# Adaptive-layer-norm block: attention with relative bias, then block-quantised gated feed-forward

A Trainium2 kernel in raw Bass, and a series of changes to it. Each change is traced through the code, then its result is given.

The kernel normalises and modulates `X`, splits queries and keys into three bf16 parts in DRAM scratch, runs attention with an additive position bias, and then applies a block-quantised feed-forward. In the attention part each of `N = H * B` items has `NC` steps of `CH` = 512 queries; at the length used, L = 2048, `NC` and `NQ` are 4. The sync engine loads items into two slots of `q_st`, `k_st` and `v_st`; the tensor engine computes the scores for the row maxima two steps ahead (`max_tile`), then logits, values and output rows; ScalarE takes exponentials, VectorE reduces maxima, builds the shift and normalises, and GPSIMD adds the gated result to `X`. Most buffer hand-overs are ordered by counting semaphores that start at `START` = 2, with `ready(i)` = i + 3, `free1(i)` = i + 2 and `free2(i)` = i + 1. `p_misc` is one PSUM bank that holds both `p_out` and the shift transpose `p_sh`.

## The inputs

The reference program's inputs, by name, type and shape:

~~~text
L0_attn_x: float32 [4, 2048, 256]
L0_attn_w_in: float32 [768, 256]
L0_attn_kernel_offsets: float32 [16, 16]
L0_attn_kernel_amplitudes: float32 [16, 16]
L0_attn_kernel_sharpness: float32 [16, 16]
L0_ffn_w_gate: float32 [704, 256]
L0_ffn_w_up: float32 [704, 256]
L0_ffn_w_down: float32 [256, 704]
L0_c: float32 [4, 256]
L0_wmod: float32 [256, 1536]
~~~

## The kernel

This version passes the check below. Parts that the changes do not touch are left out, as marked.

~~~python
import concourse.bass as bass
from concourse import mybir
from contextlib import ExitStack
P = 128
HD = 16
BLOCK = 16
VW = 32
CH = 512
PARTS = 3
Q_PARTS = (0, 0, 1, 1, 0, 2)
K_PARTS = (0, 1, 0, 1, 2, 0)
STACK = len(Q_PARTS) * HD
SHIFT_ROWS = 2
LO_SCALE = 2.0 ** 11
def adaln_block_kernel(nc, x_in, w_in, offs, amps, sharp, w_gate, w_up, w_down, c_in, wmod, out):
    fp32, bf16, fp16, i32 = mybir.dt.float32, mybir.dt.bfloat16, mybir.dt.float16, mybir.dt.int32
    ALU, ACT, AX = mybir.AluOpType, mybir.ActivationFunctionType, mybir.AxisListType
    B, L, D = x_in.shape
    H, KG = offs.shape
    FF = w_gate.shape[0]
    NT = L // P
    NC = L // CH
    TPC = CH // P
    T = B * NT
    FC = D // P
    N = H * B
    G2 = 2 * L
    GW = G2 // P
    TW = G2 - P
    FT = (FF + P - 1) // P
    FTAIL = FF - (FT - 1) * P
    HALF = min(FF // 2, CH)
    HW = L // 2
    HB = HW // CH
    EPS = 1e-5
    q_scr = nc.dram_tensor("q_scr", [B, PARTS, D, L], bf16, kind="Internal")
    k_scr = nc.dram_tensor("k_scr", [B, PARTS, D, L], bf16, kind="Internal")
    v_scr = nc.dram_tensor("v_scr", [B, NT, P, D], fp32, kind="Internal")
    g_scr = nc.dram_tensor("g_scr", [2, H, G2], fp16, kind="Internal")
    nc.disable_value_cache = True
    ctx = ExitStack()
    with ctx:
        def sem(name):
            return ctx.enter_context(nc.semaphore(name))
        def held(stack):
            return lambda name, shape, dt: stack.enter_context(nc.sbuf_tensor(name, shape, dt))
        def psum(stack):
            return lambda name, shape, dt: stack.enter_context(nc.psum_tensor(name, shape, dt))
        START = 2
        ready = lambda i: i + START + 1
        free2 = lambda i: i + START - 1
        free1 = lambda i: i + START
        def chain(eng, done, base):
            count = [0]
            def link(ins):
                count[0] += 1
                ins.then_inc(done, 1)
                eng.wait_ge(done, base + count[0])
                return count[0]
            return link
        keep = held(ctx)
        X = keep("X", [P, T, D], fp32)
        ident = keep("ident", [P, P], fp32)
        mod_row = keep("mod_row", [P, 4, B, D], fp32)
        GA, SB, CB, GB = range(4)
        ln_stat = keep("ln_stat", [P, T, 6], fp32)
        ln_tmp = keep("ln_tmp", [P, 5, T], fp32)
        rstd = keep("rstd", [P, T], fp32)
        nmr = keep("nmr", [P, T], fp32)
        wguT = keep("wguT", [P, FC, 2 * FF], fp32)
        wdT = keep("wdT", [P, FT, D], fp32)
        def ln_statistics(dve, link, s_var, s_sqrt, turn):
            even, odd = ln_stat[:, :, 0:3], ln_stat[:, :, 3:6]
            msum, mdif, sq, m2, var = (ln_tmp[:, k, :] for k in range(5))
            link(nc.vector.tensor_tensor(msum, even[:, :, 1], odd[:, :, 1], ALU.add))
            link(nc.vector.tensor_tensor(m2, even[:, :, 2], odd[:, :, 2], ALU.add))
            link(nc.vector.tensor_tensor(mdif, even[:, :, 1], odd[:, :, 1], ALU.subtract))
            link(nc.vector.tensor_tensor(sq, mdif, mdif, ALU.mult))
            link(nc.vector.tensor_scalar(m2, m2, 1.0 / D, EPS, ALU.mult, ALU.add))
# ... lines 80 to 85 left out
        def quantise(link, src, dst, absmax, inv, xn, tmp):
            nb = src.shape[1] // BLOCK
            blocks = lambda ap: ap.rearrange("p (n k) -> p n k", k=BLOCK)
            wide = lambda ap: ap.unsqueeze(2).broadcast_to((P, nb, BLOCK))
            link(nc.vector.tensor_reduce(absmax, blocks(src), AX.X, ALU.max, apply_absolute_value=True))
            link(nc.vector.tensor_scalar(absmax, absmax, 1.0 / 6.0, 1e-12, ALU.mult, ALU.max))
            link(nc.vector.reciprocal(inv, absmax))
            link(nc.vector.tensor_tensor(blocks(xn), blocks(src), wide(inv), ALU.mult))
            link(nc.vector.tensor_single_scalar(tmp.bitcast(i32), xn.bitcast(i32), 0x7F800000, ALU.bitwise_and))
            link(nc.vector.tensor_scalar(tmp, tmp, 1.0, 1.5 * 2.0 ** 22, ALU.max, ALU.mult))
            link(nc.vector.tensor_tensor(xn, xn, tmp, ALU.add))
            link(nc.vector.tensor_tensor(xn, xn, tmp, ALU.subtract))
            link(nc.vector.tensor_tensor(blocks(dst), blocks(xn), wide(absmax), ALU.mult))
        with ExitStack() as st:
# ... lines 100 to 111 left out
            s_small = sem("s_small")
            s_consts = sem("s_consts")
            s_pool1 = sem("s_pool1")
            s_dve1 = sem("s_dve1")
            s_silu = sem("s_silu")
            s_rep = sem("s_rep")
            s_modp = sem("s_modp")
            s_modr = sem("s_modr")
            s_grel = sem("s_grel")
            s_gexp = sem("s_gexp")
            s_gout = sem("s_gout")
            s_var = sem("s_var")
            s_sqrt = sem("s_sqrt")
            s_wt = sem("s_wt")
            s_wte = sem("s_wte")
            s_gst = sem("s_gst")
            s_fz = sem("s_fz")
            s_fdve = sem("s_fdve")
            s_ft = sem("s_ft")
            s_fte = sem("s_fte")
            s_fload = sem("s_fload")
            s_fq = sem("s_fq")
            with ExitStack() as st1:
                sb1, ps1 = held(st1), psum(st1)
                NG = H * KG
                rel_i = sb1("rel_i", [P, GW], i32)
                rel = sb1("rel", [P, GW], fp32)
                par = sb1("par", [P, 3, NG], fp32)
                bump = sb1("bump", [P, NG, GW], fp32)
                bump2 = sb1("bump2", [P, NG, GW], fp32)
                gval = sb1("gval", [P, H, GW], fp32)
# ... lines 143 to 146 left out
                with nc.Block() as block:
                    @block.sync
                    def _(sp):
                        with sp.Fori(0, B) as b:
                            for q in range(NC):
                                sp.dma_start(X[:, bass.ds(b * NT + q * TPC, TPC), :],
                                             x_in[bass.ds(b, 1), q * CH:(q + 1) * CH, :].rearrange(
                                                 "a (t p) d -> p (a t) d", p=P)).then_inc(s_xin, 16)
# ... lines 155 to 175 left out
                    def _(pool):
                        nc.gpsimd.memset(ident[:], 0.0)
                        nc.gpsimd.memset(revid[:], 0.0)
                        nc.gpsimd.iota(rel_i[:], pattern=[[1, GW]], base=-(L - 1), channel_multiplier=GW).then_inc(s_pool1, 1)
                        pool.wait_ge(s_pool1, 1)
                        nc.gpsimd.affine_select(out=ident[:], in_=ident[:], compare_op=ALU.not_equal, fill=1.0,
                                                base=0, pattern=[[-1, P]], channel_multiplier=1)
                        nc.gpsimd.affine_select(out=revid[:], in_=revid[:], compare_op=ALU.not_equal, fill=1.0,
                                                base=-(P - 1), pattern=[[1, P]], channel_multiplier=1).then_inc(s_consts, 1)
                    @block.vector
                    def _(dve):
# ... lines 187 to 205 left out
                        for b in range(B):
                            for slot, (piece, fix) in enumerate(((2, "gain"), (3, "as is"), (4, "one more"), (5, "gain"))):
                                dve.wait_ge(s_modp, k + 1)
                                src, dst = pm[k % 2][:, 0, 0:D], mod_row[:, slot, b, :]
# ... lines 210 to 268 left out
                with nc.Block() as block:
                    @block.sync
                    def _(sp):
                        for part in range(2):
                            sp.dma_start(g_scr[part].rearrange("h (p w) -> p h w", w=GW),
                                         gpart[:, part]).then_inc(s_gst, 16)
                        sp.wait_ge(s_gst, 32)
            with ExitStack() as st1:
                sb1, ps1 = held(st1), psum(st1)
                FR = 2 * FT * D + FC * FF
                DN = 2 * FT * D
# ... lines 280 to 296 left out
                with nc.Block() as block:
                    @block.sync
                    def _(sp):
                        sp.wait_ge(s_fz, 1)
                        for which, w in enumerate((w_gate, w_up)):
                            at = which * FT * D
                            full = FT - 1 if FTAIL < P else FT
                            sp.dma_start(f_raw[:, at:at + full * D].rearrange("p (t d) -> p t d", d=D),
                                         w[0:full * P, :].rearrange("(t p) d -> p t d", p=P)).then_inc(s_fload, 16)
                            if FTAIL < P:
                                sp.dma_start(f_raw[0:FTAIL, at + full * D:at + FT * D], w[full * P:FF, :]).then_inc(s_fload, 16)
                        sp.dma_start(f_raw[:, DN:].rearrange("p (t d) -> p t d", d=FF),
                                     w_down.rearrange("(t p) d -> p t d", p=P)).then_inc(s_fload, 16)
                    @block.vector
                    def _(dve):
                        link = chain(dve, s_fdve, 0)
                        nc.vector.memset(f_raw[:], 0.0).then_inc(s_fz, 1)
                        dve.wait_ge(s_fload, 16 * (5 if FTAIL < P else 3))
                        quantise(link, f_raw[:], f_q[:], f_max[:], f_inv[:], f_xn[:], f_tmp[:])
                        dve.sem_inc(s_fq, 1)
                    @block.tensor
                    def _(pe):
                        pe.wait_ge(s_fq, 1)
                        for k, job in enumerate(jobs):
                            if k >= 2:
                                pe.wait_ge(s_fte, k - 1)
                            for f, (src, rows, cols, dst) in enumerate(job):
                                last = nc.tensor.transpose(pf[k % 2][0:cols, f, 0:rows], src, ident[0:rows, 0:rows])
                            last.then_inc(s_ft, 1)
                    @block.scalar
                    def _(act):
                        for k, job in enumerate(jobs):
                            act.wait_ge(s_ft, k + 1)
                            for f, (src, rows, cols, dst) in enumerate(job):
                                last = nc.scalar.copy(dst, pf[k % 2][0:cols, f, 0:rows])
                            last.then_inc(s_fte, 1)
            with ExitStack() as st1:
# ... lines 334 to 342 left out
                NU = 2 * FC
# ... lines 344 to 347 left out
                with nc.Block() as block:
# ... lines 349 to 371 left out
                    def _(pe):
                        pe.sem_inc(s_tp, START)
                        pe.sem_inc(s_v, START)
                        with pe.Fori(0, B) as b:
                            for q in range(NC):
                                g, u = b * NC + q, q % 2
                                pe.wait_ge(s_hn, g + 1)
                                pe.wait_ge(s_hT, free1(g))
                                for k in range(TPC):
                                    for f in range(FC):
# ... lines 382 to 387 left out
                                for m in range(NU):
# ... lines 389 to 394 left out
                                    last.then_inc(s_qk, 1)
                                pe.wait_ge(s_vsb, free1(g))
                                for k in range(TPC):
                                    for f in range(FC):
# ... lines 399 to 402 left out
                    def _(act):
                        act.sem_inc(s_hT, START)
                        act.sem_inc(s_vsb, START)
                        for i in range(2):
                            act.sem_inc(s_part[i], 16)
                            act.sem_inc(s_vst[i], 16)
                        with act.Fori(0, B) as b:
                            for q in range(NC):
# ... lines 411 to 419 left out
                                for m in range(NU):
# ... lines 421 to 423 left out
                                    nc.scalar.mul(part[:, m % 2, 0, :], pqk[m % 2][:, :],
                                                  HD ** -0.5 if m < FC else 1.0).then_inc(s_hi, 1)
                                    act.wait_ge(s_rest, ready(i))
                                    nc.scalar.copy(part[:, m % 2, 1, :], rest[:, m % 2, :]).then_inc(s_mid, 1)
# ... lines 428 to 431 left out
                    def _(sp):
                        with sp.Fori(0, B) as b:
                            for q in range(NC):
                                g, u = b * NC + q, q % 2
                                rq = NC - 1 - q
                                for m in range(NU):
                                    scr, at = (q_scr, q) if m < FC else (k_scr, rq)
                                    sp.wait_ge(s_lo, g * NU + m + 1)
                                    f = m % FC
# ... lines 441 to 448 left out
        LEAD = 2
        QUAD = 4
        NQ = NT // QUAD
        TPQ = TPC // NQ if TPC >= NQ else 1
        STEPS = N * NC
        with ExitStack() as st:
# ... lines 455 to 464 left out
            row_max = sb("row_max", [P, 2, TPC], fp32)
            shift = sb("shift", [P, 2, SHIFT_ROWS, TPC], bf16)
            shiftT = sb("shiftT", [SHIFT_ROWS * TPC, 2, P], bf16)
            den = sb("den", [P, 2, TPC], fp32)
            o_n = sb("o_n", [P, 2, TPC, HD], fp32)
            o_g = sb("o_g", [P, 2, TPC, HD], fp32)
            ident_bf = sb("ident_bf", [P, P], bf16)
            ident16 = sb("ident16", [P, 2, P], fp16)
            fold = sb("fold", [P, VW], fp32)
            p_max = ps("p_max", [P, 2, HW], fp32)
            p_log = [ps(f"p_log{i}", [P, CH], fp32) for i in range(2)]
            p_acc = ps("p_acc", [P, CH], fp32)
            p_misc = ps("p_misc", [P, CH], fp32)
            p_out = p_misc[:, 0:TPC * VW].rearrange("p (t w) -> p t w", w=VW)
            p_sh = p_misc[0:SHIFT_ROWS * TPC, CH // 2:CH // 2 + P // 2].bitcast(bf16)
            s_setup, s_setdve = sem("s_setup"), sem("s_setdve")
            s_tab = sem("s_tab")
            s_stack = [sem(f"s_stack{i}") for i in range(2)]
            s_mx, s_ttr, s_sh, s_shp, s_shT = (sem(n) for n in ("s_mx", "s_ttr", "s_sh", "s_shp", "s_shT"))
            s_shrow = [sem(f"s_shrow{i}") for i in range(2)]
            s_adve, s_den, s_maxtab, s_turn = sem("s_adve"), sem("s_den"), sem("s_maxtab"), sem("s_turn")
            s_log, s_exp, s_pv, s_acc, s_po, s_on, s_xg, s_xup = (
                sem(n) for n in ("s_log", "s_exp", "s_pv", "s_acc", "s_po", "s_on", "s_xg", "s_xup"))
            LOADS = len(Q_PARTS) + len(K_PARTS) + 1
            with nc.Block() as block:
                @block.vector
                def _(dve):
                    link = chain(dve, s_setdve, 0)
                    nc.vector.tensor_copy(ident_bf[:], ident[:])
                    nc.vector.tensor_copy(ident16[:, 0], ident[:])
                    nc.vector.tensor_single_scalar(ident16[:, 1], ident[:], 1.0 / LO_SCALE, ALU.mult)
                    link(nc.vector.tensor_tensor(fold[:], ident[:, 0:VW], ident[:, VW:2 * VW], ALU.add))
                    link(nc.vector.tensor_tensor(fold[:], fold[:], ident[:, 2 * VW:3 * VW], ALU.add))
                    link(nc.vector.tensor_tensor(fold[:], fold[:], ident[:, 3 * VW:4 * VW], ALU.add))
                @block.gpsimd
                def _(pool):
                    nc.gpsimd.memset(v_st[:, :, :, HD:], 0.0).then_inc(s_setup, 1)
                    pool.wait_ge(s_setup, 1)
                    nc.gpsimd.memset(v_st[:, :, :, HD:HD + 1], 1.0).then_inc(s_setup, 1)
                    pool.wait_ge(s_setup, 2)
                    nc.gpsimd.memset(k_st[STACK:STACK + SHIFT_ROWS, :, :], 1.0)
            with nc.Block() as block:
                @block.sync
                def _(sp):
                    def load_tables(h):
                        for part_no in range(2):
                            sp.dma_start(bias_tab[:, h % 2, part_no, :] if isinstance(h, int) else
                                         bias_tab[:, bass.ds(h % 2, 1), part_no, :].rearrange("p a y -> p (a y)"),
                                         bass.AP(g_scr, (part_no * H + h) * G2, [[1, P], [1, TW]])).then_inc(s_tab, 16)
                    def load_item(h, b, u):
                        for scr, rows, order in ((q_scr, q_st, Q_PARTS), (k_scr, k_st, K_PARTS)):
                            for blk, pt_no in enumerate(order):
                                sp.dma_start(rows[blk * HD:(blk + 1) * HD, u, :],
                                             scr[b, pt_no, bass.ds(h * HD, HD), :]).then_inc(s_stack[u], 16)
                        sp.dma_start(v_st[:, u, :, 0:HD], v_scr[b, :, :, bass.ds(h * HD, HD)].rearrange(
                            "t p d -> p t d")).then_inc(s_stack[u], 16)
                    def store_shift(i, pr, u, c):
                        sp.wait_ge(s_shT, ready(i))
                        for r in range(SHIFT_ROWS):
                            sp.dma_start(q_st[STACK + r:STACK + r + 1, u, c * CH:(c + 1) * CH].rearrange(
                                "a (t p) -> a t p", p=P), shiftT[r * TPC:(r + 1) * TPC, pr, :]).then_inc(s_shrow[pr], 16)
                    def head(h, last):
                        for b in range(B):
                            for c in range(NC):
                                i = (h * B + b) * NC + c
                                if not (last and b == B - 1 and c == NC - 1):
                                    nb = b + (c + 1) // NC
                                    store_shift(i + 1, (c + 1) % 2, nb % 2, (c + 1) % NC)
                            if not (last and b + 2 >= B):
                                sp.wait_ge(s_log, ready((h * B + b + 1) * NC * NT - 1))
                                sp.wait_ge(s_pv, ready((h * B + b + 1) * NC * NQ - 1))
                                load_item(h + (b + 2) // B, (b + 2) % B, b % 2)
                    load_tables(0)
                    load_item(0, 0, 0)
                    load_item(0, 1, 1)
                    for pr in range(2):
                        sp.sem_inc(s_shrow[pr], 16 * SHIFT_ROWS)
                    store_shift(0, 0, 0, 0)
                    load_tables(1)
# ... lines 544 to 546 left out
                    head(H - 2, False)
                    head(H - 1, True)
                @block.tensor
                def _(pe):
                    def max_tile(i, u, c, k):
                        rows = q_st[0:STACK, u, c * CH + k * P:c * CH + (k + 1) * P]
                        for hf in range(2):
                            n = (i * TPC + k) * 2 + hf
                            pe.wait_ge(s_ttr, free2(n))
                            for x in range(HB):
                                at = hf * HW + x * CH
                                last = nc.tensor.matmul(p_max[:, hf, x * CH:(x + 1) * CH], rows,
                                                        k_st[0:STACK, u, at:at + CH], start=True, stop=True)
                            last.then_inc(s_mx, 1)
                    def max_loads(turn, u):
                        pe.wait_ge(s_stack[u], 16 * LOADS * (turn + 1))
                    def shift_rows(i, pr, begins):
                        pe.wait_ge(s_sh, ready(i))
                        if not begins:
                            pe.wait_ge(s_on, free1(i - 2))
                        pe.wait_ge(s_shT, free1(i))
                        nc.tensor.transpose(p_sh, shift[:, pr, :, :].rearrange(
                            "p r t -> p (r t)"), ident_bf[:]).then_inc(s_shp, 1)
                    def logits_quad(i, u, c, j, hs):
                        for kt in range(j * QUAD, (j + 1) * QUAD):
                            n = i * NT + kt
                            bank = p_log[kt % 2][:, :]
                            pe.wait_ge(s_exp, free2(n))
                            nc.tensor.matmul(bank, k_st[0:STACK + SHIFT_ROWS, u, kt * P:(kt + 1) * P],
                                             q_st[0:STACK + SHIFT_ROWS, u, c * CH:(c + 1) * CH], start=True, stop=False)
                            y = kt * P + c * CH
                            for part_no in range(2):
                                tab = bias_tab[:, bass.ds(hs, 1), part_no, y:y + CH].rearrange("p a y -> p (a y)")
                                last = nc.tensor.matmul(bank, ident16[:, part_no], tab, start=False, stop=part_no == 1)
                            last.then_inc(s_log, 1)
                    def values_quad(i, u, j):
                        n = i * NQ + j
                        pe.wait_ge(s_exp, ready(n * QUAD + QUAD - 1))
                        if j == 0:
                            pe.wait_ge(s_acc, free1(i))
                        for g in range(QUAD):
                            kt = j * QUAD + g
                            last = nc.tensor.matmul(p_acc[g * VW:(g + 1) * VW, :], v_st[:, u, kt, :], probs[:, kt % (2 * QUAD), :],
                                                    start=(j == 0), stop=(j == NQ - 1), tile_position=(0, g * VW))
                        last.then_inc(s_pv, 1)
                    def out_rows(i, pr):
                        pe.wait_ge(s_acc, ready(i))
                        pe.wait_ge(s_on, free1(i))
                        for k in range(TPC):
                            last = nc.tensor.matmul(p_out[:, k, :], accT[:, pr, k * P:(k + 1) * P], fold[:], start=True, stop=True)
                        last.then_inc(s_po, 1)
                    def pair(np_, kind):
                        for u in range(2):
                            n = np_ * 2 + u
                            hs = (np_ // (B // 2)) % 2
                            for c in range(NC):
                                i = n * NC + c
                                begins = kind == "first" and u == 0 and c == 0
                                more = kind != "last" or u * NC + c < 2 * NC - LEAD
                                follows = kind != "last" or u * NC + c < 2 * NC - 1
                                mc, ahead = (c + LEAD) % NC, (c + LEAD) // NC
                                mu = (u + ahead) % 2
                                pe.wait_ge(s_shrow[c % 2], 16 * SHIFT_ROWS * (n * (NC // 2) + c // 2 + 2))
                                for j in range(NQ):
                                    logits_quad(i, u, c, j, hs)
                                    if j > 0:
                                        values_quad(i, u, j - 1)
                                    elif not begins:
                                        values_quad(i - 1, u if c else 1 - u, NQ - 1)
                                    if j == 1:
                                        if follows:
                                            shift_rows(i + 1, (c + 1) % 2, begins)
                                        if not begins:
                                            out_rows(i - 1, (c + 1) % 2)
                                    if more:
                                        if j == 0 and mc == 0:
                                            max_loads(np_ + (u + ahead) // 2, mu)
                                        for k in range(j * TPQ, (j + 1) * TPQ):
                                            max_tile(i + LEAD, mu, mc, k)
                    for s in (s_mx, s_shp, s_log, s_pv, s_po):
                        pe.sem_inc(s, START)
                    max_loads(0, 0)
                    for k in range(TPC):
                        max_tile(0, 0, 0, k)
                    shift_rows(0, 0, True)
                    for k in range(TPC):
                        max_tile(1, 0, 1, k)
                    pair(0, "first")
                    with pe.Fori(1, N // 2 - 1) as np_:
                        pair(np_, "middle")
                    pair(N // 2 - 1, "last")
                    values_quad(STEPS - 1, 1, NQ - 1)
                    out_rows(STEPS - 1, (NC - 1) % 2)
                @block.scalar
                def _(act):
                    def exp_quad(i, j):
                        act.wait_ge(s_pv, free2(i * NQ + j))
                        for kt in range(j * QUAD, (j + 1) * QUAD):
                            act.wait_ge(s_log, ready(i * NT + kt))
                            nc.scalar.activation(probs[:, kt % (2 * QUAD), :], p_log[kt % 2][:, :], ACT.Exp).then_inc(s_exp, 1)
                    def copy_acc(i, pr):
                        act.wait_ge(s_pv, ready(i * NQ + NQ - 1))
                        act.wait_ge(s_po, free2(i))
                        nc.scalar.copy(accT[:, pr, :], p_acc[:, :]).then_inc(s_acc, 1)
                    def pair(np_, kind):
                        for u in range(2):
                            for c in range(NC):
                                i = (np_ * 2 + u) * NC + c
                                begins = kind == "first" and u == 0 and c == 0
                                for j in range(NQ):
                                    exp_quad(i, j)
                                    if j == 0 and not begins:
                                        copy_acc(i - 1, (c + 1) % 2)
                    for s in (s_exp, s_acc):
                        act.sem_inc(s, START)
                    pair(0, "first")
                    with act.Fori(1, N // 2 - 1) as np_:
                        pair(np_, "middle")
                    pair(N // 2 - 1, "last")
                    copy_acc(STEPS - 1, (NC - 1) % 2)
                @block.vector
                def _(dve):
                    def row_tiles(i, pr, c, ks):
                        for k in ks:
                            for hf in range(2):
                                n = (i * TPC + k) * 2 + hf
                                at = c * CH + k * P + hf * HW
                                dve.wait_ge(s_mx, ready(n))
                                dve.wait_ge(s_ttr, free2(n))
                                dve.sem_inc(s_turn, 1)
                                nc.vector.tensor_tensor_reduce(
                                    out=half_out[:, hf, :], in0=p_max[:, hf, :], in1=max_tab[:, at:at + HW], scale=1.0,
                                    scalar=-3.0e38, op0=ALU.add, op1=ALU.max,
                                    accum_out=half_max[:, pr, k, hf:hf + 1]).then_inc(s_ttr, 1)
                    def shift_parts(i, pr, base):
                        link = chain(dve, s_adve, base)
                        dve.wait_ge(s_ttr, ready((i + 1) * TPC * 2 - 1))
                        link(nc.vector.tensor_tensor(row_max[:, pr, :], half_max[:, pr, :, 0], half_max[:, pr, :, 1], ALU.max))
                        dve.wait_ge(s_shp, free2(i))
                        link(nc.vector.tensor_single_scalar(shift[:, pr, 0, :], row_max[:, pr, :], -1.0, ALU.mult))
                        nc.vector.scalar_tensor_tensor(out=shift[:, pr, 1, :], in0=row_max[:, pr, :], scalar=-1.0,
                                                       in1=shift[:, pr, 0, :], op0=ALU.mult, op1=ALU.subtract).then_inc(s_sh, 1)
                    def copy_shift(i, pr, turn):
                        dve.wait_ge(s_shp, ready(i))
                        dve.wait_ge(s_shrow[pr], 16 * SHIFT_ROWS * (turn + 1))
                        nc.vector.tensor_copy(shiftT[:, pr, :], p_sh).then_inc(s_shT, 1)
                    def normalise(i, pr):
                        dve.wait_ge(s_po, ready(i))
                        dve.wait_ge(s_xup, free2(i))
                        nc.vector.reciprocal(den[:, pr, :], p_out[:, :, HD]).then_inc(s_den, 1)
                        dve.wait_ge(s_den, i + 1)
                        nc.vector.tensor_tensor(o_n[:, pr, :, :], p_out[:, :, 0:HD],
                                                den[:, pr, :].unsqueeze(2).broadcast_to((P, TPC, HD)), ALU.mult).then_inc(s_on, 1)
                    def table(i, h):
                        dve.wait_ge(s_tab, 32 * (h + 1))
                        dve.wait_ge(s_ttr, i * TPC * 2 + START)
                        src = bias_tab[:, h % 2, 0, :] if isinstance(h, int) else bias_tab[:, bass.ds(h % 2, 1), 0, :].rearrange("p a y -> p (a y)")
                        nc.vector.tensor_copy(max_tab[:, :], src).then_inc(s_maxtab, 1)
                    def pair(np_, kind):
                        for u in range(2):
                            n = np_ * 2 + u
                            for c in range(NC):
                                i = n * NC + c
                                begins = kind == "first" and u == 0 and c == 0
                                more = kind != "last" or u * NC + c < 2 * NC - LEAD
                                follows = kind != "last" or u * NC + c < 2 * NC - 1
                                mc, ahead = (c + LEAD) % NC, (c + LEAD) // NC
                                if more and mc == 0:
                                    table(i + LEAD, (n + ahead) // B)
                                    dve.wait_ge(s_maxtab, n + ahead + 1)
                                for j in range(NQ):
                                    if more:
                                        row_tiles(i + LEAD, c % 2, mc, range(j * TPQ, (j + 1) * TPQ))
                                    if j == 1 and not begins:
                                        normalise(i - 1, (c + 1) % 2)
                                    if j == 1 and follows:
                                        copy_shift(i + 1, (c + 1) % 2, n * (NC // 2) + (c + 1) // 2)
                                if more:
                                    shift_parts(i + LEAD, c % 2, 2 * (i + LEAD))
                    for s in (s_ttr, s_sh, s_on, s_shT):
                        dve.sem_inc(s, START)
                    table(0, 0)
                    dve.wait_ge(s_maxtab, 1)
                    for i in range(LEAD):
                        row_tiles(i, i % 2, i, range(TPC))
# ... lines 732 to 734 left out
                    pair(0, "first")
                    with dve.Fori(1, N // 2 - 1) as np_:
                        pair(np_, "middle")
                    pair(N // 2 - 1, "last")
                    normalise(STEPS - 1, (NC - 1) % 2)
                @block.gpsimd
                def _(pool):
                    pool.sem_inc(s_xup, START)
                    with pool.Fori(0, H) as h:
                        with pool.Fori(0, B) as b:
                            for c in range(NC):
                                i, pr = (h * B + b) * NC + c, c % 2
                                pool.wait_ge(s_on, ready(i))
                                gate = mod_row[:, GA, bass.ds(b, 1), bass.ds(h * HD, HD)].broadcast_to((P, TPC, HD))
                                nc.gpsimd.tensor_tensor(o_g[:, pr, :, :], o_n[:, pr, :, :], gate, ALU.mult).then_inc(s_xg, 1)
                                pool.wait_ge(s_xg, i + 1)
                                rows = X[:, bass.ds(b * NT + c * TPC, TPC), bass.ds(h * HD, HD)]
                                nc.gpsimd.tensor_tensor(rows, rows, o_g[:, pr, :, :], ALU.add).then_inc(s_xup, 1)
        with ExitStack() as st:
            sb, ps = held(st), psum(st)
# ... lines 755 to 786 left out
                def _(dve):
                    with dve.Fori(0, T // 2) as t2:
                        for u in range(2):
                            last = nc.vector.bn_stats(row(ln_stat[:, bass.ds(t2 * 2 + u, 1), :]), row(X[:, bass.ds(t2 * 2 + u, 1), :]))
                        last.then_inc(s_bns, 1)
                    dve.wait_ge(s_bns, T // 2)
                    ln_statistics(dve, chain(dve, s_fdv, 0), s_var2, s_sqrt2, 1)
                @block.scalar
                def _(act):
                    act.wait_ge(s_var2, 1)
                    nc.scalar.activation(ln_tmp[:, 1, :], ln_tmp[:, 4, :], ACT.Sqrt).then_inc(s_sqrt2, 1)
            QLINKS = 9
            def tiles(eng, body):
                for t in (-2, -1, 0, 1):
                    body(t, t % 2, lambda k, t=t: 0 <= t + k < T)
                with eng.Fori(1, T // 2 - 1) as t2:
                    for u in range(2):
                        body(t2 * 2 + u, u, lambda k: True)
                for t in (T - 2, T - 1, T):
                    body(t, t % 2, lambda k, t=t: 0 <= t + k < T)
            with nc.Block() as block:
# ... lines 808 to 881 left out
                def _(pe):
                    def turn(t, u, has):
                        if has(0):
                            pe.wait_ge(s_xqT, ready(t))
                            pe.wait_ge(s_hh, free1(t))
                            for k in range(4):
                                for f in range(FC):
# ... lines 889 to 891 left out
                        if has(1):
                            pe.wait_ge(s_xq, ready(t + 1))
                            pe.wait_ge(s_xqT, free1(t + 1))
                            for f in range(FC):
                                last = nc.tensor.transpose(p_xt[:, f * P:(f + 1) * P], xq[:, 1 - u, f * P:(f + 1) * P], ident[:])
                            last.then_inc(s_xt, 1)
                        if has(-1):
                            v = 1 - u
                            pe.wait_ge(s_hq, ready(t - 1))
                            pe.wait_ge(s_hqT, free1(t - 1))
                            dst = p_ht[:, :, :].rearrange("p a c -> p (a c)")
                            for k in range(FT):
# ... lines 904 to 906 left out
                            pe.wait_ge(s_hqT, ready(t - 1))
                            pe.wait_ge(s_fo, free1(t - 1))
                            for k in range(FT):
                                rows = min(P, FF - k * P)
# ... lines 911 to 917 left out
                def _(sp):
                    with sp.Fori(0, B) as b:
                        for k in range(NT):
                            sp.wait_ge(s_res, ready(b * NT + k))
                            sp.dma_start(out[bass.ds(b, 1), k * P:(k + 1) * P, :].rearrange("a p d -> (a p) d"),
                                         res[:, k % 2, :]).then_inc(s_out[k % 2], 16)
                    for v in range(2):
                        sp.wait_ge(s_out[v], 16 * (T // 2 + 1))
_INS = ["L0_attn_x", "L0_attn_w_in", "L0_attn_kernel_offsets", "L0_attn_kernel_amplitudes",
        "L0_attn_kernel_sharpness", "L0_ffn_w_gate", "L0_ffn_w_up", "L0_ffn_w_down", "L0_c", "L0_wmod"]
def kernel(**inputs):
# ... lines 929 to 934 left out
    for name in _INS:
        a = _np.ascontiguousarray(inputs[name])
        arrays[f"in_{name}"] = a
        args.append(nc.dram_tensor(f"in_{name}", a.shape, _mybir.dt.from_np(a.dtype), kind="ExternalInput").ap())
    x = arrays["in_L0_attn_x"]
    res = nc.dram_tensor("out_x", x.shape, _mybir.dt.from_np(x.dtype), kind="ExternalOutput").ap()
# ... lines 941 to 944 left out
~~~

## The check

Each version is built for the chip and then run in the instruction-level simulator with its race detector on. The run must end, and the outputs must be finite and agree with the reference within bounds. A version can fail by a data race (a PSUM bank conflict among them), a semaphore race, a deadlock, NaN or inf, wrong values, a read of memory that it has not written, or a refusal by the build. The simulator fills memory that was never written with NaN and refuses most reads of bytes that still belong to an earlier tile.

## Change 1, to the kernel above

This one passes the check and is taken as given; later changes start from it.

~~~diff
--- before.py
+++ after.py
@@ -37,7 +37,6 @@
     k_scr = nc.dram_tensor("k_scr", [B, PARTS, D, L], bf16, kind="Internal")
     v_scr = nc.dram_tensor("v_scr", [B, NT, P, D], fp32, kind="Internal")
     g_scr = nc.dram_tensor("g_scr", [2, H, G2], fp16, kind="Internal")
-    nc.disable_value_cache = True
     ctx = ExitStack()
     with ctx:
         def sem(name):
@@ -482,7 +481,7 @@
             s_stack = [sem(f"s_stack{i}") for i in range(2)]
             s_mx, s_ttr, s_sh, s_shp, s_shT = (sem(n) for n in ("s_mx", "s_ttr", "s_sh", "s_shp", "s_shT"))
             s_shrow = [sem(f"s_shrow{i}") for i in range(2)]
-            s_adve, s_den, s_maxtab, s_turn = sem("s_adve"), sem("s_den"), sem("s_maxtab"), sem("s_turn")
+            s_adve, s_den, s_maxtab = sem("s_adve"), sem("s_den"), sem("s_maxtab")
             s_log, s_exp, s_pv, s_acc, s_po, s_on, s_xg, s_xup = (
                 sem(n) for n in ("s_log", "s_exp", "s_pv", "s_acc", "s_po", "s_on", "s_xg", "s_xup"))
             LOADS = len(Q_PARTS) + len(K_PARTS) + 1
@@ -595,6 +594,7 @@
                         for k in range(TPC):
                             last = nc.tensor.matmul(p_out[:, k, :], accT[:, pr, k * P:(k + 1) * P], fold[:], start=True, stop=True)
                         last.then_inc(s_po, 1)
+                    shift_slot = [0]
                     def pair(np_, kind):
                         for u in range(2):
                             n = np_ * 2 + u
@@ -673,7 +673,6 @@
                                 at = c * CH + k * P + hf * HW
                                 dve.wait_ge(s_mx, ready(n))
                                 dve.wait_ge(s_ttr, free2(n))
-                                dve.sem_inc(s_turn, 1)
                                 nc.vector.tensor_tensor_reduce(
                                     out=half_out[:, hf, :], in0=p_max[:, hf, :], in1=max_tab[:, at:at + HW], scale=1.0,
                                     scalar=-3.0e38, op0=ALU.add, op1=ALU.max,
~~~

## Change 2, on top of change 1

~~~diff
--- before.py
+++ after.py
@@ -559,12 +559,10 @@
                             last.then_inc(s_mx, 1)
                     def max_loads(turn, u):
                         pe.wait_ge(s_stack[u], 16 * LOADS * (turn + 1))
-                    def shift_rows(i, pr, begins):
+                    def shift_rows(i):
                         pe.wait_ge(s_sh, ready(i))
-                        if not begins:
-                            pe.wait_ge(s_on, free1(i - 2))
                         pe.wait_ge(s_shT, free1(i))
-                        nc.tensor.transpose(p_sh, shift[:, pr, :, :].rearrange(
+                        nc.tensor.transpose(p_sh, shift[:, i % 2 if isinstance(i, int) else shift_slot[0], :, :].rearrange(
                             "p r t -> p (r t)"), ident_bf[:]).then_inc(s_shp, 1)
                     def logits_quad(i, u, c, j, hs):
                         for kt in range(j * QUAD, (j + 1) * QUAD):
@@ -614,10 +612,11 @@
                                     elif not begins:
                                         values_quad(i - 1, u if c else 1 - u, NQ - 1)
                                     if j == 1:
-                                        if follows:
-                                            shift_rows(i + 1, (c + 1) % 2, begins)
                                         if not begins:
                                             out_rows(i - 1, (c + 1) % 2)
+                                        if follows:
+                                            shift_slot[0] = (c + 1) % 2
+                                            shift_rows(i + 1)
                                     if more:
                                         if j == 0 and mc == 0:
                                             max_loads(np_ + (u + ahead) // 2, mu)
@@ -628,7 +627,7 @@
                     max_loads(0, 0)
                     for k in range(TPC):
                         max_tile(0, 0, 0, k)
-                    shift_rows(0, 0, True)
+                    shift_rows(0)
                     for k in range(TPC):
                         max_tile(1, 0, 1, k)
                     pair(0, "first")
~~~

The change removes the `s_on` wait from `shift_rows`, issues `out_rows` before it at `j == 1`, and picks the `shift` slot through `i % 2` or `shift_slot`. Two things are to be checked: whether the transpose into `p_sh` is kept apart from `normalise`'s reads of `p_out` in the same `p_misc` bank, and whether the selected slot is the one `shift_parts` filled for that step.

`p_out` is columns 0 to 127 of `p_misc` on all partitions, and `p_sh` is columns 256 to 319 on partitions 0 to 7: one bank, shared in the first quadrant. `out_rows(i - 1, ...)` raises `s_po`, on which `normalise(i - 1)` reads, and the transpose for step i + 1 is now queued behind it. The transpose waits for `s_sh` and `s_shT`, both raised by vector work of step i − 1, ahead of that `normalise`.

While `more` holds, `row_tiles` at `j == 1` waits for a `max_tile` queued behind the transpose. The Trainium skill's page "PSUM — Partial Sum Buffer" says matmuls complete in program order, so `normalise` follows the transpose. In the last pair at u * NC + c = 2 * NC − 2, `more` is false and `follows` true. Nothing then separates the transpose from `normalise`, and that page forbids two engines in one bank and quadrant together.

`shift_parts` fills slot `c % 2` for step i + 2, so step i + 1 lies in `(c + 1) % 2`, which is what `shift_slot` holds. The slot is right; `p_misc` is raced.

Verdict: it fails with a data race.

Result: the version failed with a data race.

~~~text
PsumBankConflict: PSUM bank conflict (core 0): DVE READ(p_misc) and the earlier PE WRITE(p_misc) both use PSUM bank 7, partitions 0-31, and nothing orders them: the earlier instruction is PE instruction #22252 and engine DVE is only synchronized with PE instructions through #22251. Two engines may not access one 2048-byte PSUM bank within the same 32-partition quadrant at the same time, reads included and whether or not their bytes overlap (here partitions 0-7 on PE and 0-127 on DVE): the bank is one single-ported RAM per partition and the hardware does not arbitrate. On trn2 the NEFF runs to completion and NRT reports TRAINIUM_NC_ERROR_TYPE_PSUM_COLLISION (NRT_EXEC_COMPLETED_WITH_ERR, code 1004), a colliding read can return corrupted data and a colliding Activation or DVE write is mostly dropped; measured for every pairing of a PE write, an Activation read or write and a DVE read or write in one block, clean across quadrants and across banks. Order the two with a semaphore wait, or put them on different banks. (neuron-cc's scheduler fences such pairs, in a pass concourse does not run; Tile serializes the accesses to each PSUM bank.)
[cut]
~~~

## Change 3, on top of change 1

~~~diff
--- before.py
+++ after.py
@@ -559,12 +559,10 @@
                             last.then_inc(s_mx, 1)
                     def max_loads(turn, u):
                         pe.wait_ge(s_stack[u], 16 * LOADS * (turn + 1))
-                    def shift_rows(i, pr, begins):
+                    def shift_rows(i):
                         pe.wait_ge(s_sh, ready(i))
-                        if not begins:
-                            pe.wait_ge(s_on, free1(i - 2))
                         pe.wait_ge(s_shT, free1(i))
-                        nc.tensor.transpose(p_sh, shift[:, pr, :, :].rearrange(
+                        nc.tensor.transpose(p_sh, shift[:, i % 2 if isinstance(i, int) else shift_slot[0], :, :].rearrange(
                             "p r t -> p (r t)"), ident_bf[:]).then_inc(s_shp, 1)
                     def logits_quad(i, u, c, j, hs):
                         for kt in range(j * QUAD, (j + 1) * QUAD):
@@ -614,13 +612,12 @@
                                     elif not begins:
                                         values_quad(i - 1, u if c else 1 - u, NQ - 1)
                                     if j == 1:
-                                        if follows:
-                                            shift_rows(i + 1, (c + 1) % 2, begins)
                                         if not begins:
                                             out_rows(i - 1, (c + 1) % 2)
+                                        if follows:
+                                            shift_slot[0] = (c + 1) % 2
+                                            shift_rows(i + 1)
                                     if more:
-                                        if j == 0 and mc == 0:
-                                            max_loads(np_ + (u + ahead) // 2, mu)
                                         for k in range(j * TPQ, (j + 1) * TPQ):
                                             max_tile(i + LEAD, mu, mc, k)
                     for s in (s_mx, s_shp, s_log, s_pv, s_po):
@@ -628,7 +625,7 @@
                     max_loads(0, 0)
                     for k in range(TPC):
                         max_tile(0, 0, 0, k)
-                    shift_rows(0, 0, True)
+                    shift_rows(0)
                     for k in range(TPC):
                         max_tile(1, 0, 1, k)
                     pair(0, "first")
~~~

The change drops the `s_on` wait from `shift_rows`, moves that call after `out_rows` with its slot from `shift_slot`, and deletes `pair`'s `max_loads` call. Two things are to be checked: whether `max_tile` reads a new item's `q_st` and `k_st` only after `load_item`'s transfers have landed, and whether the transpose into `p_sh` is kept apart from `normalise`'s reads of `p_out` in `p_misc`.

`load_item` issues 6 + 6 + 1 = 13 transfers, each adding 16 to `s_stack[u]`, so an item has landed after 208. With the deletion, the tensor engine's one wait on these semaphores is `max_loads(0, 0)`, for slot 0. In `pair(0, "first")` at u = 0, c = NC − LEAD, `mc` is 0 and `mu` is 1. At j = 0 `max_tile` reads rows 0 to 95 of slot 1 of `q_st` and `k_st`, which `load_item(0, 1, 1)` writes. The `s_shrow` waits passed by then belong to `store_shift` copies issued after that load. The Trainium skill's page "DMA: Bandwidth & Descriptors" says completion is not FIFO per issuing engine: those copies, with a slowest dimension of 4, use 4 engines, the 16-row loads 16. The read of `k_st` races the load.

The second place holds another fault. The transpose now follows `out_rows` without `s_on`, and at step STEPS − 2 `more` is false, so no `s_mx` wait puts `normalise` behind it in the `p_misc` bank. That lies in the last pair, so `k_st` is met first.

Verdict: it fails with a data race.

Result: the version failed with a data race.

~~~text
RaceCondition: Single-core race (core 0)
READ(k_st) without proper synchronization with prior op WRITE(k_st) that updates s_stack1 to 112, but this READ only waited on s_stack1 >= 0. The prior op is SDMA packets on HWDGE queue of SP (qSPDynamicHW) engines 0,1,2,3,4,5,6,7,8,9,10,11,12,13,14,15 (#124 on engine 0).
Prior Instruction I-1713 :  SP DMACopy out=[dt.bfloat16@k_st_set+2048:[[4096, 16], [1, 2048]]] in=[dt.bfloat16@k_scr_set+1572864:[[2048, 16], [1, 2048]]] queue=qSPDynamicHW mode=Copy oob_is_err=True cce_op=AluOpType.bypass single_packet=False ant_dge_precooked=True  update:S[s_stack1]+=16
[cut]
~~~

## Change 4, on top of change 1

~~~diff
--- before.py
+++ after.py
@@ -594,7 +594,6 @@
                         for k in range(TPC):
                             last = nc.tensor.matmul(p_out[:, k, :], accT[:, pr, k * P:(k + 1) * P], fold[:], start=True, stop=True)
                         last.then_inc(s_po, 1)
-                    shift_slot = [0]
                     def pair(np_, kind):
                         for u in range(2):
                             n = np_ * 2 + u
@@ -606,6 +605,8 @@
                                 follows = kind != "last" or u * NC + c < 2 * NC - 1
                                 mc, ahead = (c + LEAD) % NC, (c + LEAD) // NC
                                 mu = (u + ahead) % 2
+                                if more and mc == 0:
+                                    max_loads(np_ + (u + ahead) // 2, mu)
                                 pe.wait_ge(s_shrow[c % 2], 16 * SHIFT_ROWS * (n * (NC // 2) + c // 2 + 2))
                                 for j in range(NQ):
                                     logits_quad(i, u, c, j, hs)
~~~

Two things are to be checked: whether the awaited `load_item` can be issued without any `logits_quad` or `values_quad` queued behind the new wait, and whether the `s_stack[mu]` threshold there matches the item `max_tile` reads next.

`mc == 0` needs c + LEAD = NC, so with `NC` = 4 the new wait stands at c = 2 of item n and awaits item n + 1. For n = 0 that is `load_item(0, 1, 1)`, issued before any step. Otherwise `head` issues it behind `s_log` at `ready(n * NC * NT - 1)` and `s_pv` at `ready(n * NC * NQ - 1)`, which cover item n − 1. The last `values_quad` of that item is queued at c = 0, j = 0 of item n. The `s_shrow` wait at c = 1 also needs `store_shift` of step n * NC + 1, which the sync engine issues after that load. Only transfers in flight are outstanding at the new wait, so no circle forms.

Each load adds 13 · 16 = 208. At u = 0 the wait names slot 1 and 208 · (np_ + 1), the count after item 2 · np_ + 1. At u = 1 it names slot 0 and 208 · (np_ + 2), the count after item 2 · np_ + 2. `max_tile` reads that `mu`. In the last pair at u = 1, 6 < 6 makes `more` false, so no absent item is awaited.

Verdict: it passes the check.

Result: the version passed the check.
